# A change to a kernel

A Trainium2 kernel in raw Bass. Each change is traced through the code before it is run; then its result is given, and at the end why.

## The inputs

From the reference program:

~~~python
kernel_name = 'mk_dlrm_tower_d1_rec_r8_6bf48a'
~~~

The reference program's inputs, by name, type and shape:

~~~text
dense_ctx: float32 [512, 16]
ids: int32 [512, 39]
tbl_0: float32 [12500, 16]
tbl_1: float32 [1000, 16]
tbl_2: float32 [125000, 16]
tbl_3: float32 [1000, 16]
tbl_4: float32 [125000, 16]
tbl_5: float32 [12500, 16]
tbl_6: float32 [1000, 16]
tbl_7: float32 [125000, 16]
tbl_8: float32 [12500, 16]
tbl_9: float32 [1000, 16]
tbl_10: float32 [12500, 16]
tbl_11: float32 [125000, 16]
tbl_12: float32 [125000, 16]
tbl_13: float32 [125000, 16]
tbl_14: float32 [1250, 16]
tbl_15: float32 [1000, 16]
tbl_16: float32 [125000, 16]
tbl_17: float32 [1000, 16]
tbl_18: float32 [1250, 16]
tbl_19: float32 [12500, 16]
tbl_20: float32 [125000, 16]
tbl_21: float32 [12500, 16]
tbl_22: float32 [125000, 16]
tbl_23: float32 [125000, 16]
tbl_24: float32 [1000, 16]
tbl_25: float32 [1000, 16]
tbl_26: float32 [125000, 16]
tbl_27: float32 [1000, 16]
tbl_28: float32 [1250, 16]
tbl_29: float32 [125000, 16]
tbl_30: float32 [12500, 16]
tbl_31: float32 [125000, 16]
tbl_32: float32 [12500, 16]
tbl_33: float32 [12500, 16]
tbl_34: float32 [12500, 16]
tbl_35: float32 [125000, 16]
tbl_36: float32 [12500, 16]
tbl_37: float32 [12500, 16]
tbl_38: float32 [1000, 16]
W_top1: float32 [400, 512]
b_top1: float32 [512]
W_top2: float32 [512, 256]
b_top2: float32 [256]
W_top3: float32 [256, 1]
L0_rec_W0: float32 [128, 1521]
L0_rec_b0: float32 [128]
L0_rec_W1: float32 [128, 4992]
L0_rec_b1: float32 [128]
L0_rec_W2: float32 [128, 4992]
L0_rec_b2: float32 [128]
~~~

## The kernel

This version passes the check below.

~~~python
import concourse.bass as bass
from concourse import mybir
from contextlib import ExitStack
FP32 = mybir.dt.float32
FP32R = mybir.dt.float32r
INT32 = mybir.dt.int32
ALU = mybir.AluOpType
ACT = mybir.ActivationFunctionType
AX = mybir.AxisListType
B, F, D, H, CTX = 512, 39, 16, 128, 16
TOP1, TOP2 = 512, 256
BLOCK_B, MACRO_B, TILE_B = 128, 32, 8
BLOCKS = B // BLOCK_B
MACROS = BLOCK_B // MACRO_B
TILES = MACRO_B // TILE_B
COLS = MACRO_B * D
SHIFTS = (F + 1) // 2
STACK = 3
ROWS = STACK * F
GROUPS = -(-SHIFTS // STACK)
SHIFT = [[k + GROUPS * i for i in range(STACK)] for k in range(GROUPS)]
GROUP_ROWS = [F * sum(s < SHIFTS for s in SHIFT[k]) for k in range(GROUPS)]
XX_ROWS = ROWS + GROUPS - 1
Z_RING = 3
QUADS = 10
GATHERS = -(-MACRO_B // STACK)
GATHER_ROWS = [F * sum(c * GATHERS + g < MACRO_B for c in range(STACK)) for g in range(GATHERS)]
STAGE_COLS = [D * min(GATHERS, MACRO_B - c * GATHERS) for c in range(STACK)]
G_BATCH = [range(8, GATHERS), range(0, 3), range(3, 6), range(6, 8)]
G_AHEAD = [2, 3, 3, 3]
EMBS = 4
S_COLUMNS = 2
S_PAIR = [1 + 9 * k // 2 for k in range(GROUPS)]
S_HIGH = [s + 1 for s in S_PAIR]
S_LOW = [s + 3 for s in S_PAIR]
S_ADD = [s + 6 for s in S_PAIR]
SPLIT = (0, 2, 4, 6)
HALVES_RING = 2
S_Z1 = 1
Q_X2 = 7
Q_LAYER2 = 4
S_Z3, S_Z3_STEP, S_Z3_OUT, S_H1, S_H2, S_Y = 15, 5, 23, 26, 31, 35
QUAD_J = [list(range(36, 39))] + [list(range(4 * q, 4 * q + 4)) for q in range(9)]
SLOTS = TILES * QUADS
RING = 5
GJ = F + 1
C1 = TOP1 // 128
C2 = TOP2 // 128
W1_PARTS = 3
TILES_BLOCK = MACROS * TILES
CHAIN_TILE = 20
A_TILE = 5
SUM_TILE = 3
def need(engine, sem, value):
    if isinstance(value, int) and value <= 0:
        return
    engine.wait_ge(sem, value)
def build(nc, table, ids, base_d, eye_d, w0_d, w1_d, w2_d, b1_d, cols_d, wt1_d, wt2_d, ctx_d, out):
    with ExitStack() as ctx:
        def sb(name, shape, dt=FP32):
            return ctx.enter_context(nc.sbuf_tensor(name, shape, dt))
        def bank(name):
            return ctx.enter_context(nc.psum_tensor(name, [128, 512], FP32))
        def sem(name):
            return ctx.enter_context(nc.semaphore(name))
        row_of = sb("row_of", [ROWS, MACROS * BLOCKS * GATHERS], INT32)
        base = sb("base", [ROWS, MACROS * BLOCKS * GATHERS], INT32)
        idx_all = sb("idx_all", [ROWS, MACROS * BLOCKS * GATHERS], INT32)
        emb = sb("emb", [ROWS, EMBS, GATHERS * D])
        xx = sb("xx", [XX_ROWS, 2, COLS])
        eye = sb("eye", [2 * F, 2 * F])
        w0 = sb("w0", [ROWS, GROUPS * H])
        w0h = sb("w0h", [ROWS, GROUPS * H], FP32R)
        w0l = sb("w0l", [ROWS, GROUPS * H], FP32R)
        w1h = sb("w1h", [H, F * H], FP32R)
        w1l = sb("w1l", [H, F * H], FP32R)
        w2 = sb("w2", [H, F, H])
        g_all = sb("g_all", [H, GJ, BLOCK_B])
        w1_raw = g_all[:, 0:F, :].rearrange("k j h -> k (j h)")
        b1 = sb("b1", [128, H])
        cols = sb("cols", [128, C1 + 2 * C2 + 2])
        b2d = sb("b2d", [128, 1])
        wt1 = sb("wt1", [128, 3, TOP1])
        wt1c = sb("wt1c", [CTX, TOP1])
        wt2 = sb("wt2", [128, C1, TOP2])
        ctxt = sb("ctxt", [CTX, B])
        fac_a = sb("fac_a", [ROWS, 2, COLS])
        fac_b = sb("fac_b", [ROWS, GROUPS, COLS])
        w0_parts = fac_b[:].rearrange("p k c -> p (k c)")[:, 0:2 * GROUPS * H].rearrange("p (a h) -> p a h", a=2)
        z0 = sb("z0", [ROWS, Z_RING, COLS])
        z0h = sb("z0h", [ROWS, HALVES_RING, COLS], FP32R)
        z0l = sb("z0l", [ROWS, HALVES_RING, COLS], FP32R)
        x1f = sb("x1f", [H, COLS])
        x1h = sb("x1h", [H, 2, COLS], FP32R)
        x1l = sb("x1l", [H, 2, COLS], FP32R)
        x0t = sb("x0t", [128, 2, TILES, GJ])
        bd = sb("bd", [128, 2, TILES, TILE_B, GJ])
        start = sb("start", [128, 2, 3, H])
        prod = sb("prod", [128, 2, 4, 4 * H])
        parts = sb("parts", [128, 2, 4, H, 2])
        chain = [parts[:, :, i // 2, :, i % 2] for i in range(4)]
        prod_sum = parts[:, :, 2:4].rearrange("p t a h i -> p t a i h")
        x2t = sb("x2t", [128, 2, H])
        z1 = sb("z1", [H, B])
        z2 = sb("z2", [H, BLOCK_B])
        z3 = sb("z3", [H, BLOCK_B])
        h1 = sb("h1", [128, C1, BLOCK_B])
        h2 = sb("h2", [128, C2, BLOCK_B])
        y = sb("y", [1, B])
        bt1 = [cols[:, c:c + 1] for c in range(C1)]
        bt2 = [cols[:, C1 + c:C1 + c + 1] for c in range(C2)]
        wt3 = [cols[:, C1 + C2 + c:C1 + C2 + c + 1] for c in range(C2)]
        b0 = cols[:, C1 + 2 * C2:C1 + 2 * C2 + 1]
        b2 = cols[:, C1 + 2 * C2 + 1:C1 + 2 * C2 + 2]
        p_u = [bank(f"p_u{i}") for i in range(RING)]
        p_x1 = bank("p_x1")
        p_g = bank("p_g")
        p_tower = bank("p_tower")
        idx_in = sem("idx_in")
        eye_in = sem("eye_in")
        w0_in = sem("w0_in")
        w1_in = [sem(f"w1_in{i}") for i in range(W1_PARTS)]
        w2_in = sem("w2_in")
        b1_in = sem("b1_in")
        cols_in = sem("cols_in")
        tower_in = sem("tower_in")
        idx_made = sem("idx_made")
        gathered = [sem(f"gathered{i}") for i in range(EMBS)]
        ones_set = sem("ones_set")
        w0_summed = sem("w0_summed")
        w0h_made = sem("w0h_made")
        w0l_made = sem("w0l_made")
        w1h_made = sem("w1h_made")
        w1l_made = sem("w1l_made")
        b2d_made = sem("b2d_made")
        x0_in = sem("x0_in")
        xx_in = sem("xx_in")
        xt_full = sem("xt_full")
        x0t_made = sem("x0t_made")
        a_in = [sem("a_in0"), sem("a_in1")]
        b_in = [sem(f"b_in{k}") for k in range(GROUPS)]
        z0_made = sem("z0_made")
        z0h_made = sem("z0h_made")
        z0l_made = sem("z0l_made")
        l0_added = sem("l0_added")
        x1f_made = sem("x1f_made")
        x1h_made = sem("x1h_made")
        x1l_made = sem("x1l_made")
        z1_made = sem("z1_made")
        bd_cleared = sem("bd_cleared")
        bd_in = [sem("bd_in0"), sem("bd_in1")]
        u_full = sem("u_full")
        a_scaled = sem("a_scaled")
        chained = sem("chained")
        summed = sem("summed")
        x2_made = sem("x2_made")
        g_full = sem("g_full")
        g_kept = sem("g_kept")
        z3_full = sem("z3_full")
        z3_made = sem("z3_made")
        h1_full = sem("h1_full")
        h1_made = sem("h1_made")
        h2_full = sem("h2_full")
        h2_made = sem("h2_made")
        y_full = sem("y_full")
        y_made = sem("y_made")
        stored = sem("stored")
        block = ctx.enter_context(nc.Block())
        def halves_free(engine, M, i):
            if i >= HALVES_RING:
                engine.wait_ge(l0_added, GROUPS * M + SPLIT[i - HALVES_RING] + 1)
            elif M > 0:
                engine.wait_ge(l0_added, GROUPS * (M - 1) + SPLIT[i - HALVES_RING] + 1)
        def over_blocks(body):
            for n in range(BLOCKS):
                body(n, n > 0, n < BLOCKS - 1)
        @block.sync
        def _(sp):
            def spread(M, par, first=False):
                e = M % EMBS
                sp.wait_ge(gathered[e], 16 * GATHERS * (M // EMBS + 1))
                at = 0
                for c in range(STACK):
                    sp.dma_start(xx[0:F, par, at:at + STAGE_COLS[c]],
                                 emb[c * F:(c + 1) * F, e, 0:STAGE_COLS[c]]).then_inc(x0_in, 16)
                    at += STAGE_COLS[c]
                sp.wait_ge(x0_in, 16 * STACK * (M + 1))
                for row in range(F, XX_ROWS, F):
                    rows = min(F, XX_ROWS - row)
                    sp.dma_start(xx[row:row + rows, par, :], xx[0:rows, par, :]).then_inc(xx_in, 16)
                sp.wait_ge(xx_in, 16 * STACK * (M + 1))
                for i in range(STACK):
                    row = -GROUPS * i % F
                    sp.dma_start(fac_a[i * F:(i + 1) * F, par, :], xx[row:row + F, par, :]).then_inc(a_in[par], 16)
                if first:
                    sp.wait_ge(w0_summed, 1)
                for k in range(GROUPS):
                    need(sp, z0_made, GROUPS * (M - 1) + k + 1)
                    sp.dma_start(fac_b[0:GROUP_ROWS[k], k, :], xx[k:k + GROUP_ROWS[k], par, :]).then_inc(b_in[k], 16)
            def place_bd(par):
                for b in range(TILE_B):
                    sp.dma_start(bd[b * D:(b + 1) * D, par, :, b, :], x0t[b * D:(b + 1) * D, par, :, :]
                                 ).then_inc(bd_in[par], 16)
            def body(n, has_prev, has_next):
                for m in range(MACROS):
                    M = n * MACROS + m
                    if has_next or m < MACROS - 2:
                        spread(M + 2, m % 2)
                    elif m < MACROS - 1:
                        sp.wait_ge(z0_made, GROUPS * (M + 2))
                    if has_next or m < MACROS - 1:
                        need(sp, g_full, TILES * M)
                        place_bd((m + 1) % 2)
            sp.dma_start(row_of[:], ids).then_inc(idx_in, 16)
            sp.dma_start(base[:], base_d).then_inc(idx_in, 16)
            sp.dma_start(eye[:], eye_d).then_inc(eye_in, 16)
            sp.dma_start(fac_b[:].rearrange("p k c -> p (k c)")[:, 0:2 * GROUPS * H], w0_d).then_inc(w0_in, 16)
            step = F * H // W1_PARTS
            for i in range(W1_PARTS):
                sp.dma_start(w1_raw[:, i * step:(i + 1) * step], w1_d[:, i * step:(i + 1) * step]).then_inc(w1_in[i], 16)
            sp.dma_start(cols[:], cols_d).then_inc(cols_in, 16)
            sp.dma_start(b1[:], b1_d).then_inc(b1_in, 16)
            spread(0, 0, first=True)
            spread(1, 1)
            sp.wait_ge(x0t_made, 1)
            sp.wait_ge(bd_cleared, 1)
            place_bd(0)
            sp.dma_start(w2[:].rearrange("k j h -> k (j h)"), w2_d).then_inc(w2_in, 16)
            sp.dma_start(wt1[:], wt1_d[0:3 * 128, :].rearrange("(c p) n -> p c n", p=128)).then_inc(tower_in, 16)
            sp.dma_start(wt1c[:], wt1_d[3 * 128:3 * 128 + CTX, :]).then_inc(tower_in, 16)
            sp.dma_start(wt2[:], wt2_d.rearrange("(c p) n -> p c n", p=128)).then_inc(tower_in, 16)
            sp.dma_start(ctxt[:], ctx_d).then_inc(tower_in, 16)
            over_blocks(body)
            sp.wait_ge(y_made, BLOCKS)
            sp.dma_start(out.rearrange("b a -> a b"), y[:]).then_inc(stored, 16)
            sp.wait_ge(stored, 16)
        @block.gpsimd
        def _(pool):
            def gather(M, g):
                rows, e, at = GATHER_ROWS[g], M % EMBS, GATHERS * M + g
                nc.gpsimd.indirect_dma_start(
                    out=emb[0:rows, e, g * D:(g + 1) * D], out_offset=None, in_=table,
                    in_offset=bass.IndirectOffsetOnAxis(ap=idx_all[0:rows, at:at + 1], axis=0)).then_inc(gathered[e], 16)
            def pairs(p, i):
                return prod[:, p, i, :].rearrange("p (a i h) -> p a i h", a=2, i=2)
            def body(n, has_prev, has_next):
                for tt in range(TILES_BLOCK):
                    T = n * TILES_BLOCK + tt
                    p, m, t = tt % 2, tt // TILES, tt % TILES
                    pool.wait_ge(a_scaled, A_TILE * T + 3)
                    need(pool, x2_made, T - 1)
                    nc.gpsimd.tensor_tensor(out=prod_sum[:, p], in0=pairs(p, 0), in1=pairs(p, 1),
                                            op=ALU.add).then_inc(summed, 1)
                    for i in (2, 3):
                        pool.wait_ge(a_scaled, A_TILE * T + 2 + i)
                        pool.wait_ge(summed, SUM_TILE * T + i - 1)
                        nc.gpsimd.tensor_tensor(out=prod_sum[:, p], in0=prod_sum[:, p], in1=pairs(p, i),
                                                op=ALU.add).then_inc(summed, 1)
                    gathers = G_BATCH[t] if has_next or m < MACROS - G_AHEAD[t] else ()
                    M = n * MACROS + m + G_AHEAD[t]
                    if 0 in gathers:
                        need(pool, x0_in, 16 * STACK * (M - EMBS + 1))
                    for g in gathers:
                        gather(M, g)
            pool.wait_ge(idx_made, 1)
            for M in (0, 1):
                for g in range(GATHERS):
                    gather(M, g)
            for g in range(8):
                gather(2, g)
            over_blocks(body)
        @block.scalar
        def _(act):
            def evac_x0t(M, pair, par):
                act.wait_ge(xt_full, M + 1)
                need(act, chained, CHAIN_TILE * TILES * (M - 1))
                need(act, a_scaled, A_TILE * TILES * (M - 1))
                need(act, bd_in[par], 16 * TILE_B * pair)
                nc.scalar.activation(x0t[:, par, :, 0:F],
                                     p_x1[:, 0:TILES * 2 * F].rearrange("p (t j) -> p t j", j=2 * F)[:, :, 0:F],
                                     ACT.Copy).then_inc(x0t_made, 1)
            def high_half(M, i):
                k, r = SPLIT[i], i % HALVES_RING
                rows = GROUP_ROWS[k]
                act.wait_ge(z0_made, GROUPS * M + k + 1)
                halves_free(act, M, i)
                nc.scalar.activation(z0h[0:rows, r, :], z0[0:rows, k % Z_RING, :], ACT.Copy).then_inc(z0h_made, 1)
            def evac_x1(M):
                act.wait_ge(l0_added, GROUPS * (M + 1))
                need(act, z1_made, M)
                need(act, x1l_made, M)
                need(act, x1h_made, M)
                nc.scalar.activation(x1f[:], p_x1[:], ACT.Identity, bias=b0).then_inc(x1f_made, 1)
            def make_x1h(M, par):
                act.wait_ge(x1f_made, M + 1)
                need(act, u_full, SLOTS * (M - 1))
                nc.scalar.activation(x1h[:, par, :], x1f[:], ACT.Copy).then_inc(x1h_made, 1)
            def keep_g(T, tt):
                act.wait_ge(g_full, T + 1)
                nc.scalar.activation(g_all[:, :, TILE_B * tt:TILE_B * (tt + 1)],
                                     p_g[:, 0:TILE_B * GJ].rearrange("h (b j) -> h j b", j=GJ),
                                     ACT.Copy).then_inc(g_kept, 1)
            def scale_quad(T, tt, q):
                p, par, t = tt % 2, (tt // TILES) % 2, tt % TILES
                act.wait_ge(u_full, QUADS * T + q + 1)
                if q == 0:
                    need(act, chained, CHAIN_TILE * (T - 2) + 4)
                    dst = start[:, p].rearrange("p a h -> p (a h)")
                else:
                    need(act, summed, SUM_TILE * (T - 2) + 3)
                    dst = prod[:, p, q // 2 - 1, :]
                u = p_u[(QUADS * tt + q) % RING]
                for i, j in enumerate(QUAD_J[q]):
                    last = nc.scalar.activation(dst[:, i * H:(i + 1) * H], u[:, i * H:(i + 1) * H], ACT.Copy,
                                                scale=x0t[:, par, t, j:j + 1])
                last.then_inc(a_scaled, 1)
            def tower_z(n):
                act.wait_ge(g_kept, TILES_BLOCK * (n + 1))
                nc.scalar.activation(z2[:], g_all[:, F, :], ACT.Copy).then_inc(z3_made, 1)
                act.wait_ge(z3_full, n + 1)
                nc.scalar.activation(z3[:], p_tower[:, 0:BLOCK_B], ACT.Identity, bias=b2d[:]).then_inc(z3_made, 1)
            def tower_h1(n, p_h1):
                act.wait_ge(h1_full, n + 1)
                for c in range(C1):
                    nc.scalar.activation(h1[:, c, :], p_h1[:, c * BLOCK_B:(c + 1) * BLOCK_B], ACT.Relu,
                                         bias=bt1[c]).then_inc(h1_made, 1)
            def tower_h2(n):
                act.wait_ge(h2_full, n + 1)
                for c in range(C2):
                    nc.scalar.activation(h2[:, c, :], p_tower[:, c * BLOCK_B:(c + 1) * BLOCK_B], ACT.Relu,
                                         bias=bt2[c]).then_inc(h2_made, 1)
            def tower_y(n):
                act.wait_ge(y_full, n + 1)
                nc.scalar.activation(y[0:1, bass.ds(BLOCK_B * n, BLOCK_B)], p_tower[0:1, 0:BLOCK_B],
                                     ACT.Copy).then_inc(y_made, 1)
            def body(n, has_prev, has_next):
                for m in range(MACROS):
                    M = n * MACROS + m
                    prepares = has_next or m < MACROS - 1
                    act.wait_ge(x0t_made, M + 1)
                    for s in range(SLOTS):
                        tt = m * TILES + s // QUADS
                        q = s % QUADS
                        T = n * TILES_BLOCK + tt
                        if prepares and s == S_COLUMNS:
                            evac_x0t(M + 1, n * (MACROS // 2) + (m + 1) // 2, (m + 1) % 2)
                        for i in range(len(SPLIT)):
                            if prepares and s == S_HIGH[SPLIT[i]]:
                                high_half(M + 1, i)
                        if prepares and s == S_ADD[-1]:
                            evac_x1(M + 1)
                            make_x1h(M + 1, (m + 1) % 2)
                        if q == Q_LAYER2 and (has_prev or tt > 1):
                            if tt == 2:
                                need(act, z3_made, 2 * n)
                            keep_g(T - 2, (tt - 2) % TILES_BLOCK)
                        if has_prev and m == 0:
                            if s == S_Z3_OUT:
                                tower_z(n - 1)
                            if s == S_H1:
                                tower_h1(n - 1, p_tower)
                            if s == S_H2:
                                tower_h2(n - 1)
                            if s == S_Y:
                                tower_y(n - 1)
                        if q % 2 == 0:
                            scale_quad(T, tt, q)
            act.wait_ge(w0_summed, 1)
            nc.scalar.activation(w0h[:], w0[:], ACT.Copy).then_inc(w0h_made, 1)
            step = F * H // W1_PARTS
            for i in range(W1_PARTS):
                act.wait_ge(w1_in[i], 16)
                nc.scalar.activation(w1h[:, i * step:(i + 1) * step], w1_raw[:, i * step:(i + 1) * step],
                                     ACT.Copy).then_inc(w1h_made, 1)
            act.wait_ge(cols_in, 16)
            nc.scalar.mul(b2d[:], b2, float(D)).then_inc(b2d_made, 1)
            act.wait_ge(b2d_made, 1)
            act.wait_ge(ones_set, 1)
            evac_x0t(0, 0, 0)
            for i in range(len(SPLIT)):
                high_half(0, i)
            evac_x1(0)
            make_x1h(0, 0)
            act.wait_ge(w1l_made, W1_PARTS)
            over_blocks(body)
            n = BLOCKS - 1
            for tt in (TILES_BLOCK - 2, TILES_BLOCK - 1):
                keep_g(TILES_BLOCK * n + tt, tt)
            tower_z(n)
            tower_h1(n, p_u[0])
            tower_h2(n)
            tower_y(n)
        @block.vector
        def _(dve):
            def product(M, pair, par, k):
                rows = GROUP_ROWS[k]
                dve.wait_ge(a_in[par], 16 * STACK * (pair + 1))
                dve.wait_ge(b_in[k], 16 * (M + 1))
                need(dve, l0_added, GROUPS * M + max(k - Z_RING + 1, 0))
                nc.vector.tensor_tensor(out=z0[0:rows, k % Z_RING, :], in0=fac_b[0:rows, k, :], in1=fac_a[0:rows, par, :],
                                        op=ALU.mult).then_inc(z0_made, 1)
            def low_half(M, i):
                k, r = SPLIT[i], i % HALVES_RING
                rows = GROUP_ROWS[k]
                dve.wait_ge(z0h_made, len(SPLIT) * M + i + 1)
                halves_free(dve, M, i)
                nc.vector.tensor_tensor(out=z0l[0:rows, r, :], in0=z0[0:rows, k % Z_RING, :],
                                        in1=z0h[0:rows, r, :].bitcast(FP32), op=ALU.subtract).then_inc(z0l_made, 1)
            def make_x1l(M, par):
                dve.wait_ge(x1h_made, M + 1)
                need(dve, u_full, SLOTS * (M - 1))
                nc.vector.tensor_tensor(out=x1l[:, par, :], in0=x1f[:], in1=x1h[:, par, :].bitcast(FP32),
                                        op=ALU.subtract).then_inc(x1l_made, 1)
            def sum_z1(M):
                dve.wait_ge(x1f_made, M + 1)
                nc.vector.tensor_reduce(out=z1[:, bass.ds(M * MACRO_B, MACRO_B)],
                                        in_=x1f[:].rearrange("h (b d) -> h b d", d=D),
                                        op=ALU.add, axis=AX.X).then_inc(z1_made, 1)
            def chain_quad(T, tt, q):
                p, par, t = tt % 2, (tt // TILES) % 2, tt % TILES
                k = q // 2
                dve.wait_ge(u_full, QUADS * T + q + 1)
                if k == 0:
                    dve.wait_ge(a_scaled, A_TILE * T + 1)
                    need(dve, x2_made, T - 1)
                u = p_u[(QUADS * tt + q) % RING]
                for i, j in enumerate(QUAD_J[q]):
                    if k == 0:
                        add = b1[:] if i == 0 else start[:, p, i - 1, :]
                    else:
                        add = chain[i][:, p]
                        dve.wait_ge(chained, CHAIN_TILE * T + 4 * (k - 1) + i + 1)
                    nc.vector.scalar_tensor_tensor(
                        out=chain[i][:, p], in0=u[:, i * H:(i + 1) * H], scalar=x0t[:, par, t, j:j + 1],
                        in1=add, op0=ALU.mult, op1=ALU.add).then_inc(chained, 1)
            def fold_x2(T, p):
                dve.wait_ge(chained, CHAIN_TILE * (T + 1))
                dve.wait_ge(summed, SUM_TILE * (T + 1))
                need(dve, g_full, T - 1)
                nc.vector.tensor_reduce(out=x2t[:, p, :], in_=parts[:, p].rearrange("p a h i -> p h a i"),
                                        op=ALU.add, axis=AX.XY).then_inc(x2_made, 1)
            def body(n, has_prev, has_next):
                for m in range(MACROS):
                    M = n * MACROS + m
                    prepares = has_next or m < MACROS - 1
                    dve.wait_ge(x0t_made, M + 1)
                    for s in range(SLOTS):
                        tt = m * TILES + s // QUADS
                        q = s % QUADS
                        T = n * TILES_BLOCK + tt
                        if q == Q_X2 and (has_prev or tt > 0):
                            fold_x2(T - 1, (tt + 1) % 2)
                        if s == S_Z1:
                            sum_z1(M)
                        for k in range(GROUPS):
                            if prepares and s == S_PAIR[k]:
                                product(M + 1, n * (MACROS // 2) + (m + 1) // 2, (m + 1) % 2, k)
                        for i in range(len(SPLIT)):
                            if prepares and s == S_LOW[SPLIT[i]]:
                                low_half(M + 1, i)
                        if prepares and s == S_ADD[-1] + 1:
                            make_x1l(M + 1, (m + 1) % 2)
                        if q % 2 == 1:
                            chain_quad(T, tt, q)
            dve.wait_ge(idx_in, 32)
            nc.vector.tensor_tensor(out=idx_all[:], in0=row_of[:], in1=base[:], op=ALU.add).then_inc(idx_made, 1)
            nc.vector.memset(bd[:], 0.0).then_inc(bd_cleared, 1)
            nc.vector.memset(x0t[:], 1.0).then_inc(ones_set, 1)
            dve.wait_ge(w0_in, 16)
            nc.vector.tensor_tensor(out=w0[:], in0=w0_parts[:, 0], in1=w0_parts[:, 1], op=ALU.add).then_inc(w0_summed, 1)
            step = F * H // W1_PARTS
            for i in range(W1_PARTS):
                dve.wait_ge(w1h_made, i + 1)
                nc.vector.tensor_tensor(out=w1l[:, i * step:(i + 1) * step], in0=w1_raw[:, i * step:(i + 1) * step],
                                        in1=w1h[:, i * step:(i + 1) * step].bitcast(FP32),
                                        op=ALU.subtract).then_inc(w1l_made, 1)
            dve.wait_ge(b1_in, 16)
            dve.wait_ge(w0h_made, 1)
            nc.vector.tensor_tensor(out=w0l[:], in0=w0[:], in1=w0h[:].bitcast(FP32), op=ALU.subtract).then_inc(w0l_made, 1)
            for k in range(GROUPS):
                product(0, 0, 0, k)
                if k in SPLIT:
                    low_half(0, SPLIT.index(k))
            make_x1l(0, 0)
            over_blocks(body)
            T = TILES_BLOCK * BLOCKS - 1
            fold_x2(T, T % 2)
        @block.tensor
        def _(pe):
            def columns_on_partitions(M, par):
                pe.wait_ge(xx_in, 16 * STACK * (M + 1))
                need(pe, x1f_made, M)
                for t in range(TILES):
                    last = nc.tensor.transpose(p_x1[:, t * 2 * F:(t + 1) * 2 * F],
                                               xx[0:2 * F, par, t * 128:(t + 1) * 128], eye[:])
                last.then_inc(xt_full, 1)
            def add_group(M, k):
                rows = GROUP_ROWS[k]
                if k == 0:
                    pe.wait_ge(x0t_made, M + 1)
                h = slice(k * H, (k + 1) * H)
                first, final = k == 0, k == GROUPS - 1
                if k in SPLIT:
                    i = SPLIT.index(k)
                    zh, zl = z0h[0:rows, i % HALVES_RING, :], z0l[0:rows, i % HALVES_RING, :]
                    pe.wait_ge(z0h_made, len(SPLIT) * M + i + 1)
                    nc.tensor.matmul(p_x1[:], w0h[0:rows, h], zh, start=first, stop=False)
                    nc.tensor.matmul(p_x1[:], w0l[0:rows, h], zh, start=False, stop=False)
                    pe.wait_ge(z0l_made, len(SPLIT) * M + i + 1)
                    nc.tensor.matmul(p_x1[:], w0h[0:rows, h], zl, start=False, stop=final).then_inc(l0_added, 1)
                else:
                    pe.wait_ge(z0_made, GROUPS * M + k + 1)
                    nc.tensor.matmul(p_x1[:], w0[0:rows, h], z0[0:rows, k % Z_RING, :],
                                     start=first, stop=final).then_inc(l0_added, 1)
            def bank_free(T, q):
                T0, q0 = divmod(QUADS * T + q - RING, QUADS)
                if T0 < 0:
                    return
                if q0 % 2 == 0:
                    pe.wait_ge(a_scaled, A_TILE * T0 + q0 // 2 + 1)
                else:
                    pe.wait_ge(chained, CHAIN_TILE * T0 + 4 * (q0 // 2 + 1))
            def quad(T, tt, q):
                par, t = (tt // TILES) % 2, tt % TILES
                bank_free(T, q)
                js = QUAD_J[q]
                u = p_u[(QUADS * tt + q) % RING][:, 0:len(js) * H]
                xh = x1h[:, par, t * 128:(t + 1) * 128]
                xl = x1l[:, par, t * 128:(t + 1) * 128]
                wh = w1h[:, js[0] * H:(js[-1] + 1) * H]
                wl = w1l[:, js[0] * H:(js[-1] + 1) * H]
                nc.tensor.matmul(u, xh, wh, start=True, stop=False)
                nc.tensor.matmul(u, xh, wl, start=False, stop=False)
                nc.tensor.matmul(u, xl, wh, start=False, stop=True).then_inc(u_full, 1)
            def layer2(T, tt, pair, par):
                t, p = tt % TILES, tt % 2
                pe.wait_ge(x2_made, T + 1)
                pe.wait_ge(bd_in[par], 16 * TILE_B * (pair + 1))
                need(pe, g_kept, T)
                nc.tensor.matmul(p_g[:, 0:TILE_B * GJ], x2t[:, p, :], bd[:, par, t].rearrange("p b j -> p (b j)"),
                                 start=True, stop=True).then_inc(g_full, 1)
            def tower_z3(n, j0, j1):
                if j0 == 0:
                    pe.wait_ge(g_kept, TILES_BLOCK * (n + 1))
                    pe.wait_ge(w2_in, 16)
                for j in range(j0, j1):
                    last = nc.tensor.matmul(p_tower[:, 0:BLOCK_B], w2[:, j, :], g_all[:, j, :],
                                            start=(j == 0), stop=(j == F - 1))
                if j1 == F:
                    last.then_inc(z3_full, 1)
            def tower_1_early(n, p_h1):
                pe.wait_ge(tower_in, 64)
                pe.wait_ge(z1_made, MACROS * (n + 1))
                for c in range(C1):
                    o, h = p_h1[:, c * BLOCK_B:(c + 1) * BLOCK_B], slice(c * 128, (c + 1) * 128)
                    nc.tensor.matmul(o, wt1[:, 0, h], z1[:, bass.ds(BLOCK_B * n, BLOCK_B)], start=(c == 0), stop=False)
                    nc.tensor.matmul(o, wt1c[:, h], ctxt[:, bass.ds(BLOCK_B * n, BLOCK_B)], start=False, stop=False)
            def tower_1_late(n, p_h1):
                pe.wait_ge(z3_made, 2 * (n + 1))
                for c in range(C1):
                    o, h = p_h1[:, c * BLOCK_B:(c + 1) * BLOCK_B], slice(c * 128, (c + 1) * 128)
                    nc.tensor.matmul(o, wt1[:, 1, h], z2[:], start=False, stop=False)
                    last = nc.tensor.matmul(o, wt1[:, 2, h], z3[:], start=False, stop=(c == C1 - 1))
                last.then_inc(h1_full, 1)
            def tower_2(n):
                for i in range(C1):
                    pe.wait_ge(h1_made, C1 * n + i + 1)
                    for c in range(C2):
                        last = nc.tensor.matmul(p_tower[:, c * BLOCK_B:(c + 1) * BLOCK_B], wt2[:, i, c * 128:(c + 1) * 128],
                                                h1[:, i, :], start=(i == 0 and c == 0),
                                                stop=(i == C1 - 1 and c == C2 - 1))
                last.then_inc(h2_full, 1)
            def tower_3(n):
                pe.wait_ge(h2_made, C2 * (n + 1))
                for i in range(C2):
                    last = nc.tensor.matmul(p_tower[0:1, 0:BLOCK_B], wt3[i], h2[:, i, :], start=(i == 0), stop=(i == C2 - 1))
                last.then_inc(y_full, 1)
            def prepare(M, par, s):
                if s == S_COLUMNS:
                    columns_on_partitions(M, par)
                for k in range(GROUPS):
                    if s == S_ADD[k]:
                        add_group(M, k)
            def body(n, has_prev, has_next):
                for m in range(MACROS):
                    M = n * MACROS + m
                    pe.wait_ge(x1h_made, M + 1)
                    pe.wait_ge(x1l_made, M + 1)
                    for s in range(SLOTS):
                        tt = m * TILES + s // QUADS
                        q = s % QUADS
                        T = n * TILES_BLOCK + tt
                        if has_next or m < MACROS - 1:
                            prepare(M + 1, (m + 1) % 2, s)
                        if q == Q_LAYER2 and (has_prev or tt > 1):
                            mm = (tt - 2) // TILES
                            layer2(T - 2, (tt - 2) % TILES_BLOCK, n * (MACROS // 2) + mm // 2, mm % 2)
                        if has_prev and m == 0:
                            if S_Z3 <= s < S_Z3_OUT:
                                tower_z3(n - 1, S_Z3_STEP * (s - S_Z3), min(F, S_Z3_STEP * (s - S_Z3 + 1)))
                            if s == S_H1:
                                pe.wait_ge(z3_made, 2 * n)
                                tower_1_early(n - 1, p_tower)
                                tower_1_late(n - 1, p_tower)
                            if s == S_H2:
                                pe.wait_ge(h1_made, C1 * n)
                                tower_2(n - 1)
                            if s == S_Y:
                                tower_3(n - 1)
                        quad(T, tt, q)
            pe.wait_ge(eye_in, 16)
            columns_on_partitions(0, 0)
            pe.wait_ge(w0l_made, 1)
            for k in range(GROUPS):
                add_group(0, k)
            pe.wait_ge(w1l_made, W1_PARTS)
            over_blocks(body)
            n = BLOCKS - 1
            T = TILES_BLOCK * BLOCKS - 1
            pair = MACROS * BLOCKS // 2 - 1
            layer2(T - 1, TILES_BLOCK - 2, pair, 1)
            bank_free(T + 1, 0)
            tower_1_early(n, p_u[0])
            layer2(T, TILES_BLOCK - 1, pair, 1)
            tower_z3(n, 0, F)
            tower_1_late(n, p_u[0])
            tower_2(n)
            tower_3(n)
def kernel(**inputs):
    import numpy as np
    import concourse.bacc as bacc
    from concourse.bass_utils import run_bass_kernel_spmd
    x = {k: np.asarray(v) for k, v in inputs.items()}
    f32 = np.float32
    w0 = x["L0_rec_W0"].reshape(H, F, F)
    w0ab = np.zeros((STACK, F, 2, GROUPS, H), f32)
    for k in range(GROUPS):
        for i in range(STACK):
            a, b = (np.arange(F) - GROUPS * i) % F, (np.arange(F) + k) % F
            if SHIFT[k][i] < SHIFTS:
                w0ab[i, :, 0, k] = w0[:, a, b].T
            if 0 < SHIFT[k][i] < SHIFTS:
                w0ab[i, :, 1, k] = w0[:, b, a].T
    w0ab = w0ab.reshape(ROWS, 2 * GROUPS * H)
    w_j = {n: x[f"L0_rec_W{n}"].reshape(H, F, H).transpose(2, 1, 0).reshape(H, F * H) for n in (1, 2)}
    cols = np.concatenate([x["b_top1"].reshape(C1, 128).T, x["b_top2"].reshape(C2, 128).T,
                           x["W_top3"].reshape(C2, 128).T, x["L0_rec_b0"][:, None], x["L0_rec_b2"][:, None]], axis=1)
    sizes = [x[f"tbl_{f}"].shape[0] for f in range(F)]
    samples = np.pad(x["ids"].reshape(-1, MACRO_B, F), ((0, 0), (0, STACK * GATHERS - MACRO_B), (0, 0)))
    ids = samples.reshape(-1, STACK, GATHERS, F).transpose(1, 3, 0, 2).reshape(ROWS, -1)
    first_row = np.concatenate([[0], np.cumsum(sizes)[:-1]]).astype(np.int32)
    base = np.broadcast_to(np.tile(first_row, STACK)[:, None], ids.shape)
    arrays = {
        "table": np.concatenate([x[f"tbl_{f}"] for f in range(F)]),
        "ids": ids, "base": base,
        "eye": np.eye(2 * F, dtype=f32),
        "w0ab": w0ab, "w1": w_j[1], "w2": w_j[2],
        "b1": np.broadcast_to(x["L0_rec_b1"], (128, H)),
        "cols": cols, "wt1": x["W_top1"], "wt2": x["W_top2"], "ctx": x["dense_ctx"].T,
    }
    arrays = {k + "_in": np.ascontiguousarray(v) for k, v in arrays.items()}
    nc = bacc.Bacc("TRN2", target_bir_lowering=False, num_devices=1)
    def declare(name, a):
        return nc.dram_tensor(name, a.shape, mybir.dt.from_np(a.dtype), kind="ExternalInput").ap()
    args = [declare(name, a) for name, a in arrays.items()]
    out = nc.dram_tensor("out", (B, 1), FP32, kind="ExternalOutput").ap()
    build(nc, *args, out)
    result = run_bass_kernel_spmd(nc, [arrays], core_ids=[0])
    return result.results[0]["out"]
~~~

## The check

Each version is built for the chip and then run in the instruction-level simulator with its race detector on. The run must end, and the outputs must be finite and agree with the reference within bounds. A version can fail by a data race, a semaphore race, a deadlock, NaN or inf, wrong values, a read of memory that it has not written, or a refusal by the build. The simulator fills memory that was never written with NaN and refuses most reads of bytes that still belong to an earlier tile.

## Change 1, to the kernel above

~~~diff
--- before.py
+++ after.py
@@ -34,10 +34,10 @@
 S_HIGH = [s + 1 for s in S_PAIR]
 S_LOW = [s + 3 for s in S_PAIR]
 S_ADD = [s + 6 for s in S_PAIR]
-SPLIT = (0, 2, 4, 6)
+SPLIT = tuple(range(GROUPS))
 HALVES_RING = 2
 S_Z1 = 1
-Q_X2 = 7
+Q_X2 = 5
 Q_LAYER2 = 4
 S_Z3, S_Z3_STEP, S_Z3_OUT, S_H1, S_H2, S_Y = 15, 5, 23, 26, 31, 35
 QUAD_J = [list(range(36, 39))] + [list(range(4 * q, 4 * q + 4)) for q in range(9)]
@@ -48,8 +48,12 @@
 C2 = TOP2 // 128
 W1_PARTS = 3
 TILES_BLOCK = MACROS * TILES
-CHAIN_TILE = 20
-A_TILE = 5
+ACT_QUADS = (0, 2, 4, 5, 7, 9)
+DVE_QUADS = (1, 3, 6, 8)
+STARTS = 7
+SUMS = 8
+CHAIN_TILE = 4 * len(DVE_QUADS)
+A_TILE = len(ACT_QUADS)
 SUM_TILE = 3
 def need(engine, sem, value):
     if isinstance(value, int) and value <= 0:
@@ -69,7 +73,6 @@
         emb = sb("emb", [ROWS, EMBS, GATHERS * D])
         xx = sb("xx", [XX_ROWS, 2, COLS])
         eye = sb("eye", [2 * F, 2 * F])
-        w0 = sb("w0", [ROWS, GROUPS * H])
         w0h = sb("w0h", [ROWS, GROUPS * H], FP32R)
         w0l = sb("w0l", [ROWS, GROUPS * H], FP32R)
         w1h = sb("w1h", [H, F * H], FP32R)
@@ -88,6 +91,7 @@
         fac_b = sb("fac_b", [ROWS, GROUPS, COLS])
         w0_parts = fac_b[:].rearrange("p k c -> p (k c)")[:, 0:2 * GROUPS * H].rearrange("p (a h) -> p a h", a=2)
         z0 = sb("z0", [ROWS, Z_RING, COLS])
+        w0 = z0[:].rearrange("p r c -> p (r c)")[:, 0:GROUPS * H]
         z0h = sb("z0h", [ROWS, HALVES_RING, COLS], FP32R)
         z0l = sb("z0l", [ROWS, HALVES_RING, COLS], FP32R)
         x1f = sb("x1f", [H, COLS])
@@ -95,11 +99,11 @@
         x1l = sb("x1l", [H, 2, COLS], FP32R)
         x0t = sb("x0t", [128, 2, TILES, GJ])
         bd = sb("bd", [128, 2, TILES, TILE_B, GJ])
-        start = sb("start", [128, 2, 3, H])
+        start = sb("start", [128, 2, STARTS, H])
         prod = sb("prod", [128, 2, 4, 4 * H])
-        parts = sb("parts", [128, 2, 4, H, 2])
-        chain = [parts[:, :, i // 2, :, i % 2] for i in range(4)]
-        prod_sum = parts[:, :, 2:4].rearrange("p t a h i -> p t a i h")
+        parts = sb("parts", [128, 2, (SUMS + 4) // 2, H, 2])
+        chain = [parts[:, :, i // 2, :, i % 2] for i in range(SUMS)]
+        prod_sum = parts[:, :, SUMS // 2:].rearrange("p t a h i -> p t a i h")
         x2t = sb("x2t", [128, 2, H])
         z1 = sb("z1", [H, B])
         z2 = sb("z2", [H, BLOCK_B])
@@ -247,12 +251,12 @@
                 for tt in range(TILES_BLOCK):
                     T = n * TILES_BLOCK + tt
                     p, m, t = tt % 2, tt // TILES, tt % TILES
-                    pool.wait_ge(a_scaled, A_TILE * T + 3)
+                    pool.wait_ge(a_scaled, A_TILE * T + 4)
                     need(pool, x2_made, T - 1)
                     nc.gpsimd.tensor_tensor(out=prod_sum[:, p], in0=pairs(p, 0), in1=pairs(p, 1),
                                             op=ALU.add).then_inc(summed, 1)
                     for i in (2, 3):
-                        pool.wait_ge(a_scaled, A_TILE * T + 2 + i)
+                        pool.wait_ge(a_scaled, A_TILE * T + 3 + i)
                         pool.wait_ge(summed, SUM_TILE * T + i - 1)
                         nc.gpsimd.tensor_tensor(out=prod_sum[:, p], in0=prod_sum[:, p], in1=pairs(p, i),
                                                 op=ALU.add).then_inc(summed, 1)
@@ -303,12 +307,16 @@
             def scale_quad(T, tt, q):
                 p, par, t = tt % 2, (tt // TILES) % 2, tt % TILES
                 act.wait_ge(u_full, QUADS * T + q + 1)
-                if q == 0:
+                a = ACT_QUADS.index(q)
+                if a == 0:
                     need(act, chained, CHAIN_TILE * (T - 2) + 4)
-                    dst = start[:, p].rearrange("p a h -> p (a h)")
+                    dst = start[:, p, 0:3].rearrange("p a h -> p (a h)")
+                elif a == 1:
+                    need(act, chained, CHAIN_TILE * (T - 2) + 8)
+                    dst = start[:, p, 3:7].rearrange("p a h -> p (a h)")
                 else:
                     need(act, summed, SUM_TILE * (T - 2) + 3)
-                    dst = prod[:, p, q // 2 - 1, :]
+                    dst = prod[:, p, a - 2, :]
                 u = p_u[(QUADS * tt + q) % RING]
                 for i, j in enumerate(QUAD_J[q]):
                     last = nc.scalar.activation(dst[:, i * H:(i + 1) * H], u[:, i * H:(i + 1) * H], ACT.Copy,
@@ -363,7 +371,7 @@
                                 tower_h2(n - 1)
                             if s == S_Y:
                                 tower_y(n - 1)
-                        if q % 2 == 0:
+                        if q in ACT_QUADS:
                             scale_quad(T, tt, q)
             act.wait_ge(w0_summed, 1)
             nc.scalar.activation(w0h[:], w0[:], ACT.Copy).then_inc(w0h_made, 1)
@@ -418,20 +426,22 @@
                                         op=ALU.add, axis=AX.X).then_inc(z1_made, 1)
             def chain_quad(T, tt, q):
                 p, par, t = tt % 2, (tt // TILES) % 2, tt % TILES
-                k = q // 2
+                k = DVE_QUADS.index(q)
                 dve.wait_ge(u_full, QUADS * T + q + 1)
+                if k < 2:
+                    dve.wait_ge(a_scaled, A_TILE * T + k + 1)
                 if k == 0:
-                    dve.wait_ge(a_scaled, A_TILE * T + 1)
                     need(dve, x2_made, T - 1)
                 u = p_u[(QUADS * tt + q) % RING]
                 for i, j in enumerate(QUAD_J[q]):
-                    if k == 0:
-                        add = b1[:] if i == 0 else start[:, p, i - 1, :]
+                    c = 4 * (k % 2) + i
+                    if k < 2:
+                        add = b1[:] if c == 0 else start[:, p, c - 1, :]
                     else:
-                        add = chain[i][:, p]
-                        dve.wait_ge(chained, CHAIN_TILE * T + 4 * (k - 1) + i + 1)
+                        add = chain[c][:, p]
+                        dve.wait_ge(chained, CHAIN_TILE * T + c + 1)
                     nc.vector.scalar_tensor_tensor(
-                        out=chain[i][:, p], in0=u[:, i * H:(i + 1) * H], scalar=x0t[:, par, t, j:j + 1],
+                        out=chain[c][:, p], in0=u[:, i * H:(i + 1) * H], scalar=x0t[:, par, t, j:j + 1],
                         in1=add, op0=ALU.mult, op1=ALU.add).then_inc(chained, 1)
             def fold_x2(T, p):
                 dve.wait_ge(chained, CHAIN_TILE * (T + 1))
@@ -460,7 +470,7 @@
                                 low_half(M + 1, i)
                         if prepares and s == S_ADD[-1] + 1:
                             make_x1l(M + 1, (m + 1) % 2)
-                        if q % 2 == 1:
+                        if q in DVE_QUADS:
                             chain_quad(T, tt, q)
             dve.wait_ge(idx_in, 32)
             nc.vector.tensor_tensor(out=idx_all[:], in0=row_of[:], in1=base[:], op=ALU.add).then_inc(idx_made, 1)
@@ -500,7 +510,7 @@
                     pe.wait_ge(x0t_made, M + 1)
                 h = slice(k * H, (k + 1) * H)
                 first, final = k == 0, k == GROUPS - 1
-                if k in SPLIT:
+                if True:
                     i = SPLIT.index(k)
                     zh, zl = z0h[0:rows, i % HALVES_RING, :], z0l[0:rows, i % HALVES_RING, :]
                     pe.wait_ge(z0h_made, len(SPLIT) * M + i + 1)
@@ -508,18 +518,14 @@
                     nc.tensor.matmul(p_x1[:], w0l[0:rows, h], zh, start=False, stop=False)
                     pe.wait_ge(z0l_made, len(SPLIT) * M + i + 1)
                     nc.tensor.matmul(p_x1[:], w0h[0:rows, h], zl, start=False, stop=final).then_inc(l0_added, 1)
-                else:
-                    pe.wait_ge(z0_made, GROUPS * M + k + 1)
-                    nc.tensor.matmul(p_x1[:], w0[0:rows, h], z0[0:rows, k % Z_RING, :],
-                                     start=first, stop=final).then_inc(l0_added, 1)
             def bank_free(T, q):
                 T0, q0 = divmod(QUADS * T + q - RING, QUADS)
                 if T0 < 0:
                     return
-                if q0 % 2 == 0:
-                    pe.wait_ge(a_scaled, A_TILE * T0 + q0 // 2 + 1)
+                if q0 in ACT_QUADS:
+                    pe.wait_ge(a_scaled, A_TILE * T0 + ACT_QUADS.index(q0) + 1)
                 else:
-                    pe.wait_ge(chained, CHAIN_TILE * T0 + 4 * (q0 // 2 + 1))
+                    pe.wait_ge(chained, CHAIN_TILE * T0 + 4 * (DVE_QUADS.index(q0) + 1))
             def quad(T, tt, q):
                 par, t = (tt // TILES) % 2, tt % TILES
                 bank_free(T, q)
~~~

### Trace

1. Hunks in order.
- `SPLIT` becomes 0..6 and `Q_X2` 7→5: z0h/z0l traffic and the fold slot.
- `ACT_QUADS`, `DVE_QUADS`, `STARTS`, `SUMS`, `CHAIN_TILE`=16, `A_TILE`=6.
- The `w0` tensor goes; `w0` is now a view of `z0`, columns 0..895.
- `start` has 7 rows, `parts` 6 pairs; `chain` has 8 entries and `prod_sum` starts at pair 4.
- Pool waits on `a_scaled`: +4, +5, +6.
- `scale_quad`: destinations by ACT index; two `chained` waits.
- ACT loop filter.
- `chain_quad`: index, waits, chain number.
- DVE loop filter.
- `add_group`: split form always; the fp32 branch is removed.
- `bank_free`: counts per owner.

2. Space: does the growth fit? `start` goes from 3072 to 7168 bytes, `parts` from 8192 to 12288, and `w0` releases 3584, so net +4608. Sum of bytes per partition:
- ids, base and idx 2112, emb 2816, xx 4096, eye 312: 9336.
- w0h/w0l 7168, w1h/w1l 39936, w2 19968, g_all 20480: 96888.
- b1, cols, b2d 556, then wt1 6144, wt1c 2048, wt2 4096, ctxt 2048: 111780.
- fac_a 4096, fac_b 14336, z0 6144, z0h/z0l 8192, x1f 2048, x1h/x1l 8192: 154788.
- x0t 1280, bd 10240, start 7168, prod 16384, parts 12288, x2t 1024: 203172.
- z1 2048, z2/z3 1024, h1 2048, h2 1024, y 2048: 211364.

The Trainium skill's SBUF page gives about 208 KiB usable. The margin is about 1,450 bytes, and padding eye, cols and b2d costs under 100. It fits.

3. Split ring with seven groups. Uses i=0,2,4,6 take half 0; 1,3,5 take half 1. For M>0 and i=0, `halves_free` waits for `7*(M-1)+SPLIT[-2]+1` = 7(M-1)+6, which is group 5, yet half 0 was last read by group 6. Is group 6 still reading? `high_half(M,0)` first waits for `z0_made` 7M+1. That product had `need(dve, l0_added, GROUPS * M + max(k - Z_RING + 1, 0))` = 7M, so group 6 is finished. `low_half` follows that product on DVE, whose own wait was for 7M. For i=1 the wait is 7M, which covers group 5. For i=2, count 7M+1 covers group 0. The short wait is covered by the product's wait.

4. z0 ring: the product for k=3 waits for l0_added 7M+1. PE increments that after waiting for `z0h_made` and `z0l_made`, so both readers of slot 0 are done. PE no longer reads z0 or w0. The removed branch's z0_made wait is subsumed by ACT's wait before z0h_made.

5. Progress over a macro. S_PAIR = 1,5,10,14,19,23,28; HIGH = 2,6,11,15,20,24,29; LOW = 4,8,13,17,22,26,31; ADD = 7,11,16,20,25,29,34. `high_half` i=3 at 15 needs group 1, added at 11. i=6 at 29 needs group 4, added at 25. The product for k=6 at 28 needs group 3, added at 20. PE at 34 needs DVE's slot 31, whose earlier quads are already issued. PE leads its consumers by a ring of 5 only. In the prologue, ACT's i=2 waits for group 0; PE needs x0t_made 1, w0l_made 1, z0h_made 1 and z0l_made 1, all supplied earlier. No cycle.

6. Quads. q=0 (3 columns) fills start 0..2; q=2 fills start 3..6; q=4,5,7,9 fill prod 0..3. Pool's first add reads prod 0 and 1 after 6T+4, then prod 2 after +5 and prod 3 after +6. Correct.
DVE: q=1 gives c=0..3 with b1 and start 0..2 after 6T+1; q=3 gives c=4..7 with start 3..6 after 6T+2. q=6 and q=8 read chain c after 16T+c+1: at T=0, c=7 waits for 8, the increment of q=3's fourth operation. Correct.
Overwrites: start 0..2 at T waits for 16(T-2)+4 and start 3..6 for 16(T-2)+8, both exact. prod waits for 3(T-2)+3.

7. Parts. Pairs 0..3 hold eight chains, pairs 4..5 hold prod_sum as [2,2,H], and `fold_x2` reduces 12 terms. Every one is written before `chained` 16(T+1) and `summed` 3(T+1). Does fold at q=5 hang? fold(T-1) needs ACT's q=9 of tile T-1 and Pool, neither of which needs DVE's q=6 of T. Its g_full need is T-2, from layer2(T-3) in tile T-1. layer2(T-2) in tile T needs fold(T-2), done in tile T-1. It runs.

8. Banks. `bank_free(T,q)` names the quad five earlier. At T=1, q=0 it is T0=0, q0=5: an ACT quad, a_scaled 4. At q=1 it is q0=6: DVE index 2, chained 12, its last column. At the end, `bank_free(64, 0)` gives T0=63, q0=5, a_scaled 382, and bank 0 is indeed that quad's, so the tower may take p_u[0]. Each bank has one consumer engine per use and PE waits for it, so there is no collision.

9. evac_x0t counts: 16·4·(M-1) and 6·4·(M-1) equal all operations through macro M-2. They scale with the constants.

10. The w0 alias: w0 covers z0 slot 0 and columns 0..383 of slot 1. DVE writes it before w0_summed; ACT reads it after that wait; DVE's w0l subtraction reads it after `dve.wait_ge(w0h_made, 1)`. Then `product(0, 0, 0, 0)` overwrites slot 0. ACT's read is ordered by the same wait. DVE's own read for w0l precedes the write with no wait on w0l_made; a_in and b_in do not imply it. Can the write overtake the read? The Trainium skill's VectorE page says the queue is strict FIFO, and that the next op does not start until the pipe empties, but warns that this does not make a read-after-write safe. It also notes that an unheld op may start earlier. Here the hazard is write-after-read: the earlier stream must have been consumed before a later write emerges. The code itself waits on `x2_made` for a like hazard in `chain_quad`, so a detector demanding a semaphore remains possible. This stays open as a risk, not a shown fault.

11. Numerics and legality: odd groups now use high and low fp32r parts, dropping only low×low, like the even ones. Group 6 uses 78 rows on all operands. start is true at k=0's first matmul only and stop at k=6's last. `w0[:]` is a legal slice of a view.

12. Weighing: counts, rings, banks, progress and space all close. The riskiest new access is the first product's write over w0. ACT's read is closed by `dve.wait_ge(w0h_made, 1)` and DVE's own read by in-order execution only. A pass is forecast, with a data race on that alias as the leading alternative.

Verdict before the run: it passes the check (chance of passing: 69 in 100).

### Result

The version failed with a data race.

~~~text
RaceCondition: Single-core race (core 0)
WRITE(z0) without proper synchronization with prior op READ(z0) which is DVE instruction #8, but this WRITE is only synchronized with DVE instructions through #4.
Prior Instruction I-4734 : DVE TensorTensor wait:S[w0h_made]>=1 out=[dt.float32r@w0l_set:[[896, 117], [1, 896]]] in=[dt.float32@z0_set:[[1536, 117], [1, 896]], dt.float32@w0h_set:[[896, 117], [1, 896]]] op=AluOpType.subtract  update:S[w0l_made]++1
Current Instruction I-4737 : DVE TensorTensor wait:S[b_in0]>=16 out=[dt.float32@z0_set:[[1536, 117], [1, 512]]] in=[dt.float32@fac_b_set:[[3584, 117], [1, 512]], dt.float32@fac_a_set:[[1024, 117], [1, 512]]] op=AluOpType.mult  update:S[z0_made]++1
~~~

## Trying a fix

Step 10 found this fault: READ(z0), I-4734, is the w0l subtraction through the w0 alias; WRITE(z0), I-4737, is product(0, 0, 0, 0). The write is synchronized only through DVE #4, the read is #8. The read's w0l_made increment must be awaited.

~~~diff
--- before.py
+++ after.py
@@ -488,4 +488,5 @@
             dve.wait_ge(w0h_made, 1)
             nc.vector.tensor_tensor(out=w0l[:], in0=w0[:], in1=w0h[:].bitcast(FP32), op=ALU.subtract).then_inc(w0l_made, 1)
+            dve.wait_ge(w0l_made, 1)
             for k in range(GROUPS):
                 product(0, 0, 0, k)
~~~

One wait before the prologue loop orders the subtraction's read before the products for k=0 and k=1, the two that first overwrite w0's 896 columns. ACT's read is already ordered by w0h_made. The increment comes from the preceding DVE instruction, so no cycle arises, and no count or space changes. Later slot reuse waits on l0_added, chains on chained and x2_made. A hidden second fault in the seven-group split or the bounds remains the main risk. Chance of passing: 90 in 100.

The patched version passed the check.

The pass confirms that the missing wait on `w0l_made` was the fault and that no second one hid behind it in this check; the patched version was not run on a chip. It cures the fault with a real completion wait and keeps the alias and the seven-way split. The wait could also stand inside `product`, ahead of its write.

## Why change 1 failed

The deciding rule is the checker's, shown by the message: a DVE write after an earlier DVE instruction's read of the same bytes must be ordered after that read's completion by a wait, made directly or through another engine, or by an explicit drain. The waits of `product(0, 0, 0, 0)` on `a_in` and `b_in[0]` do not supply one, and its `l0_added` need is 0. Before the change, `w0` was a tensor of its own, so the same two instructions touched different bytes.

Whether a chip would be harmed is unclear. The Trainium skill's VectorE page measures stale same-engine reads after writes. This pair is a write after a read, so those measurements do not show harm here.

The trace in hindsight. Step 10 named the exact pair, then left it as "This stays open as a risk, not a shown fault", and step 12 let it rest on "in-order execution only". That assumed that queue order might satisfy the race detector. Step 10 also credited the VectorE page with saying that the queue is strict FIFO; that page describes the pipeline drain, and the strict FIFO statement stands on the TensorE and PSUM pages.

The printed kernel argued against the assumption: ACT waits `act.wait_ge(b2d_made, 1)` on its own increment, and `chain_quad` waits on `chained`, DVE's own semaphore. Those protect reads after writes, but they show that same-engine order is not taken as completion. Step 10's comparison with `x2_made` was the closest: that wait protects DVE's own reads of `parts` before `chain_quad` overwrites them.

Step 3's cover of the short wait by the product's wait agrees with the patched version, which keeps `halves_free` and passed.

To carry over. When a tensor becomes a view of another buffer, list its last reader on every engine, the writer's own engine included, and require a wait, or for a reader on the writer's own engine a wait or an explicit drain, that orders that read's completion before the first new write to its bytes. The wait may be direct or run through another engine, as `l0_added` does for the later reuse of `z0`; queue order did not satisfy this checker.
